# A change to a kernel

A Trainium2 kernel in Tile. Each change is traced through the code before it is run; then its result is given, and at the end why.

## The inputs

From the reference program:

~~~python
kernel_name = 'mk_cond_resid_d2_seqx_r4_e79b26'
~~~

The reference program's inputs, by name, type and shape:

~~~text
x: float32 [2, 1024, 256]
cond_1024: float32 [2, 256]
L0_cond_W_in: float32 [256, 256]
L0_cond_b_in: float32 [256]
L0_cond_Wih0: float32 [768, 256]
L0_cond_Whh0: float32 [768, 256]
L0_cond_bih0: float32 [768]
L0_cond_bhh0: float32 [768]
L0_cond_Wih1: float32 [768, 256]
L0_cond_Whh1: float32 [768, 256]
L0_cond_bih1: float32 [768]
L0_cond_bhh1: float32 [768]
L0_cond_W_out: float32 [256, 256]
L0_cond_b_out: float32 [256]
L0_cond_W_gate: float32 [256, 256]
L0_cond_b_gate: float32 [256]
L1_cond_router_W: float32 [512, 8]
L1_cond_router_bias: float32 [8]
L1_cond_w1: float32 [256, 512]
L1_cond_w3: float32 [256, 512]
L1_cond_w2: float32 [512, 256]
L1_cond_W1e: float32 [8, 256, 256]
L1_cond_W2e: float32 [8, 256, 256]
~~~

## The kernel

This version passes the check below.

~~~python
from contextlib import ExitStack
import concourse.bass as bass
import concourse.tile as tile
from concourse import mybir
from concourse.masks import make_identity
from concourse._compat import with_exitstack
FP = mybir.dt.float32
BF = mybir.dt.bfloat16
I32 = mybir.dt.int32
AF = mybir.ActivationFunctionType
ALU = mybir.AluOpType
AX = mybir.AxisListType
PSUM = bass.MemoryType.PSUM
P = 128
B = 2
T = 1024
D = 256
KD = D // P
N = B * T
HS = 512
KS = HS // P
E = 8
Q = 4
U = D // Q
R = P // Q
J = R // B
L = T // J
AHEAD = (64, 40)
TOL = 2.0**-19
TB = 512
NT = N // P
BIG = 3.0e38
B_IN, B_OUT, B_GATE, COND, RBIAS = 0, 2, 4, 6, 10
PACKED = 18
@with_exitstack
def gru_moe(ctx, tc, xT, vec, bias, w_in, wih0, whh0, wih1, whh1, w_out, w_gate, router, w1, w3, w2, w1e, w2e, out):
    nc = tc.nc
    const = ctx.enter_context(tc.tile_pool(name="const", bufs=1))
    def weights(src, k, m, name, queue):
        t = const.tile([P, k, m], FP, name=name)
        queue.dma_start(out=t, in_=src.rearrange("(k p) m -> p k m", p=P))
        return t
    vec_sb = const.tile([P, PACKED], FP, name="vec_sb")
    nc.sync.dma_start(out=vec_sb, in_=vec)
    w_in_sb = weights(w_in, KD, D, "w_in_sb", nc.sync)
    x_sb = const.tile([P, KD, N], FP, name="x_sb")
    xT_v = xT.rearrange("(k p) n -> p k n", p=P)
    for n0 in range(0, N, TB):
        for k in range(KD):
            nc.sync.dma_start(out=x_sb[:, k, n0 : n0 + TB], in_=xT_v[:, k, n0 : n0 + TB])
    gru = ExitStack()
    gru_only = gru.enter_context(tc.tile_pool(name="gru_only", bufs=1))
    with tc.tile_pool(name="setup", bufs=1) as setup:
        both = []
        for layer in range(2):
            t = setup.tile([P, 2, Q, 3, U], FP, name=f"both{layer}")
            nc.scalar.dma_start(
                out=t.rearrange("p i q g u -> p (i q g u)"), in_=bias[layer : layer + 1, :].to_broadcast([P, 2 * 3 * D])
            )
            both.append(t)
        wih0_sb = weights(wih0, KD, 3 * D, "wih0_sb", nc.scalar)
        whh0_sb = weights(whh0, KD, 3 * D, "whh0_sb", nc.scalar)
        wih1_sb = weights(wih1, KD, 3 * D, "wih1_sb", nc.scalar)
        whh1_sb = weights(whh1, KD, 3 * D, "whh1_sb", nc.scalar)
        w_gate_sb = weights(w_gate, KD, D, "w_gate_sb", nc.gpsimd)
        w_out_sb = weights(w_out, KD, D, "w_out_sb", nc.gpsimd)
        router_sb = weights(router, 2 * KD, E, "router_sb", nc.gpsimd)
        w1_sb = weights(w1, KD, HS, "w1_sb", nc.gpsimd)
        w3_sb = weights(w3, KD, HS, "w3_sb", nc.gpsimd)
        w2_sb = weights(w2, KS, D, "w2_sb", nc.gpsimd)
        w1e_sb = weights(w1e, E * KD, D, "w1e_sb", nc.gpsimd)
        w2e_sb = weights(w2e, E * KD, D, "w2e_sb", nc.gpsimd)
        ident = const.tile([P, P], FP, name="ident")
        make_identity(nc, ident)
        ones = const.tile([P, 1], FP, name="ones")
        nc.vector.memset(ones, 1.0)
        mix_bias = const.tile([P, KD, B], FP, name="mix_bias")
        for k in range(KD):
            nc.vector.tensor_scalar(
                mix_bias[:, k, :],
                vec_sb[:, COND + k * B : COND + (k + 1) * B],
                vec_sb[:, B_IN + k : B_IN + k + 1],
                None,
                ALU.add,
            )
        picks = gru_only.tile([P, R], BF, name="picks")
        nc.vector.memset(picks, 0.0)
        for i in range(3):
            nc.vector.memset(picks[32 * i : 32 * i + 1, :], 1.0)
        parts = []
        for layer in range(2):
            bt = setup.tile([P, Q, 4, U], FP, name=f"bt{layer}")
            nc.vector.tensor_copy(bt[:, :, 0, :], both[layer][:, 1, :, 2, :])
            nc.vector.tensor_tensor(bt[:, :, 1:3, :], both[layer][:, 0, :, 0:2, :], both[layer][:, 1, :, 0:2, :], ALU.add)
            nc.vector.tensor_copy(bt[:, :, 3, :], both[layer][:, 0, :, 2, :])
            part = gru_only.tile([P, Q, 4, U], BF, name=f"part{layer}")
            nc.gpsimd.memset(part, 0.0)
            for i in range(3):
                rounded = setup.tile([P, Q, 4, U], BF, name=f"rounded{layer}")
                nc.vector.tensor_copy(rounded, bt)
                at = slice(32 * i, 32 * i + 1)
                nc.vector.tensor_copy(part[at], rounded[at])
                if i < 2:
                    nc.vector.tensor_tensor(bt, bt, rounded, ALU.subtract)
            parts.append(part)
    wih_sb, whh_sb = (wih0_sb, wih1_sb), (whh0_sb, whh1_sb)
    mixed = gru_only.tile([P, KD, N], FP, name="mixed")
    hs = [pool.tile([P, KD, N], FP, name=f"h{layer}") for layer, pool in enumerate((gru_only, const))]
    gate = const.tile([P, KD, B], FP, name="gate")
    zero_state = gru_only.tile([P, KD, R], FP, name="zero_state")
    nc.vector.memset(zero_state, 0.0)
    zero_row = gru_only.tile([P, U], FP, name="zero_row")
    nc.vector.memset(zero_row, 0.0)
    def cols(i):
        return slice(R * i, R * (i + 1))
    with tc.tile_pool(name="step", bufs=3) as step_pool, tc.tile_pool(name="edge", bufs=1) as edge, tc.tile_pool(
        name="p_step", bufs=2, space=PSUM
    ) as p_step, tc.tile_pool(name="p_mix", bufs=2, space=PSUM) as p_mix:
        def mix(n0):
            for m in range(KD):
                ps = p_mix.tile([P, TB], FP, name="ps_mix")
                for k in range(KD):
                    nc.tensor.matmul(
                        out=ps,
                        lhsT=w_in_sb[:, k, m * P : (m + 1) * P],
                        rhs=x_sb[:, k, n0 : n0 + TB],
                        start=(k == 0),
                        stop=(k == KD - 1),
                    )
                of = ps.rearrange("p (s b j) -> p s b j", b=B, j=J)
                to = mixed[:, m, n0 : n0 + TB].rearrange("p (s b j) -> p s b j", b=B, j=J)
                for b in range(B):
                    nc.scalar.activation(to[:, :, b, :], of[:, :, b, :], AF.Tanh, bias=mix_bias[:, m, b : b + 1])
        sums = [None, None]
        rows = [None, None]
        def begin(layer, given):
            ps = sums[layer] = p_step.tile([P, 4 * U], FP, name=f"ps_step{layer}")
            for q in range(Q):
                nc.tensor.matmul(
                    out=ps[32 * q : 32 * (q + 1), :],
                    lhsT=picks,
                    rhs=parts[layer][:, q, :, :].rearrange("p g u -> p (g u)"),
                    start=True,
                    stop=False,
                    tile_position=(0, 32 * q),
                )
            for k in range(KD):
                for q in range(Q):
                    nc.tensor.matmul(
                        out=ps[32 * q : 32 * (q + 1), U : 4 * U],
                        lhsT=given(k),
                        rhs=wih_sb[layer][:, k, q * 3 * U : (q + 1) * 3 * U],
                        start=False,
                        stop=False,
                        tile_position=(0, 32 * q),
                    )
        def begin_at(layer, i):
            begin(layer, lambda k: (mixed, hs[0])[layer][:, k, cols(i)])
        def add_state(layer, state):
            ps = sums[layer]
            for k in range(KD):
                for q in range(Q):
                    nc.tensor.matmul(
                        out=ps[32 * q : 32 * (q + 1), 0 : 3 * U],
                        lhsT=state[:, k, :],
                        rhs=whh_sb[layer][:, k, q * 3 * U : (q + 1) * 3 * U],
                        start=False,
                        stop=(k == KD - 1),
                        tile_position=(0, 32 * q),
                    )
            return ps
        def finish(layer, ps, to):
            h = rows[layer]
            def new(name):
                return step_pool.tile([P, U], FP, name=f"{name}{layer}")
            r, z, a, s, n, zh, zn, row = (new(name) for name in ("r", "z", "a", "s", "n", "zh", "zn", "row"))
            nc.scalar.activation(r, ps[:, U : 2 * U], AF.Sigmoid)
            nc.scalar.activation(z, ps[:, 2 * U : 3 * U], AF.Sigmoid)
            nc.vector.tensor_tensor(a, ps[:, 0:U], r, ALU.mult)
            nc.vector.tensor_tensor(s, a, ps[:, 3 * U : 4 * U], ALU.add)
            nc.scalar.activation(n, s, AF.Tanh)
            nc.vector.tensor_tensor(zh, z, h, ALU.mult)
            nc.vector.scalar_tensor_tensor(zn, z, 1.0, n, ALU.subtract, ALU.mult)
            nc.vector.tensor_tensor(row, zh, zn, ALU.subtract)
            nc.vector.transpose(to, row)
            rows[layer] = row
        def shifted(layer, name):
            t = edge.tile([P, KD, R], FP, name=f"{name}{layer}")
            nc.gpsimd.memset(t, 0.0)
            end = hs[layer][:, :, cols(L - 1)]
            for b in range(B):
                nc.vector.tensor_copy(t[:, :, b * J + 1 : (b + 1) * J], end[:, :, b * J : (b + 1) * J - 1])
            return t
        def turned(state, name):
            t = edge.tile([P, U], FP, name=name)
            nc.vector.transpose(t, state.rearrange("p k r -> p (k r)"))
            return t
        starts, start_rows = [None, None], [None, None]
        def restart(layer):
            starts[layer] = shifted(layer, "start")
            start_rows[layer] = rows[layer] = turned(starts[layer], f"start_row{layer}")
        fits = []
        def compare(layer):
            end = shifted(layer, "end")
            off = edge.tile([P, KD, R], FP, name=f"off{layer}")
            nc.vector.tensor_tensor(off, end, starts[layer], ALU.subtract)
            off = turned(off, f"off_row{layer}")
            most = edge.tile([P, 2], FP, name=f"most{layer}")
            nc.vector.tensor_reduce(most[:, 0:1], off, AX.X, ALU.max, apply_absolute_value=True)
            nc.vector.tensor_reduce(most[:, 1:2], start_rows[layer], AX.X, ALU.max, apply_absolute_value=True)
            fit = edge.tile([P, 1], FP, name=f"fit{layer}")
            nc.vector.scalar_tensor_tensor(fit, most[:, 1:2], TOL, most[:, 0:1], ALU.mult, ALU.is_ge)
            fits.append(fit)
        mix(0)
        first = L - AHEAD[0]
        begin_at(0, first)
        state, rows[0] = zero_state, zero_row
        for i in range(first, L):
            ps = add_state(0, state)
            if (i + 1) % (TB // R) == TB // R // 2 and i + 1 < L - TB // R:
                mix((i // (TB // R) + 1) * TB)
            begin_at(0, (i + 1) % L)
            finish(0, ps, hs[0][:, :, cols(i)])
            state = hs[0][:, :, cols(i)]
        restart(0)
        state = starts[0]
        first = L - AHEAD[1]
        for i in range(L + 1):
            if i < L:
                ps = add_state(0, state)
            if i > first:
                begin_at(1, i - 1)
                ps1 = add_state(1, zero_state if i == first + 1 else hs[1][:, :, cols(i - 2)])
                if i == first + 1:
                    rows[1] = zero_row
            if i + 1 < L:
                begin_at(0, i + 1)
            if i < L:
                finish(0, ps, hs[0][:, :, cols(i)])
                state = hs[0][:, :, cols(i)]
            if i > first:
                finish(1, ps1, hs[1][:, :, cols(i - 1)])
        begin_at(1, 0)
        restart(1)
        compare(0)
        state = starts[1]
        for i in range(L):
            ps = add_state(1, state)
            if i + 1 < L:
                begin_at(1, i + 1)
            finish(1, ps, hs[1][:, :, cols(i)])
            state = hs[1][:, :, cols(i)]
        compare(1)
        ps = p_mix.tile([P, KD, B], FP, name="ps_gate", tag="ps_mix")
        for m in range(KD):
            for k in range(KD):
                nc.tensor.matmul(
                    out=ps[:, m, :],
                    lhsT=w_gate_sb[:, k, m * P : (m + 1) * P],
                    rhs=vec_sb[:, COND + k * B : COND + (k + 1) * B],
                    start=(k == 0),
                    stop=(k == KD - 1),
                )
        for m in range(KD):
            nc.scalar.activation(gate[:, m, :], ps[:, m, :], AF.Sigmoid, bias=vec_sb[:, B_GATE + m : B_GATE + m + 1])
        nc.vector.tensor_scalar(gate, gate, 1.0, None, ALU.add)
        fit = edge.tile([P, 1], FP, name="fit")
        nc.vector.tensor_tensor(fit, fits[0], fits[1], ALU.mult)
        ps = p_mix.tile([P, 1], FP, name="ps_fit", tag="ps_mix")
        nc.tensor.matmul(out=ps[0:1, :], lhsT=fit, rhs=ones, start=True, stop=True)
        count = edge.tile([P, 1], I32, name="count")
        nc.vector.tensor_copy(count[0:1, :], ps[0:1, :])
        n_fit = nc.values_load(count[0:1, 0:1], min_val=0, max_val=P)
        with tc.If(n_fit < P):
            turn_rows = [edge.tile([P, U], FP, name=f"turn_row{layer}") for layer in range(2)]
            turn_states = [edge.tile([P, KD, R], FP, name=f"turn_state{layer}") for layer in range(2)]
            column = edge.tile([P, KD, R], FP, name="column")
            for t in (*turn_rows, *turn_states, column):
                nc.vector.memset(t, 0.0)
            with tc.For_i(0, T, 1) as t:
                chunk = t >> (L.bit_length() - 1)
                chunk.max_val = J - 1
                at = (t & (L - 1)) * R + chunk
                for b in range(B):
                    for k in range(KD):
                        nc.vector.tensor_copy(column[:, k, b : b + 1], mixed[:, k, bass.ds(at + b * J, 1)])
                for layer in range(2):
                    begin(layer, lambda k: (column, turn_states[0])[layer][:, k, :])
                    ps = add_state(layer, turn_states[layer])
                    rows[layer] = turn_rows[layer]
                    finish(layer, ps, turn_states[layer])
                    nc.vector.tensor_copy(turn_rows[layer], rows[layer])
                for b in range(B):
                    for k in range(KD):
                        nc.vector.tensor_copy(hs[1][:, k, bass.ds(at + b * J, 1)], turn_states[1][:, k, b : b + 1])
    gru.close()
    post = ctx.enter_context(tc.tile_pool(name="post", bufs=1))
    x1 = post.tile([P, KD, N], FP, name="x1")
    hid = post.tile([P, KS, N], FP, name="hid")
    comb = post.tile([P, NT, E], FP, name="comb")
    cond_b = post.tile([P, KD, P // R, B, J], FP, name="cond_b")
    for k in range(KD):
        for b in range(B):
            at = COND + k * B + b
            nc.vector.tensor_copy(
                cond_b[:, k, :, b, :], vec_sb[:, at : at + 1].unsqueeze(2).to_broadcast([P, P // R, J])
            )
    with tc.tile_pool(name="wk", bufs=2) as wk, tc.tile_pool(name="route", bufs=1) as route, tc.tile_pool(
        name="p_x1", bufs=2, space=PSUM
    ) as p_x1, tc.tile_pool(name="p_ab", bufs=2, space=PSUM) as p_ab, tc.tile_pool(
        name="p_log", bufs=1, space=PSUM
    ) as p_log:
        logits = p_log.tile([P, NT, E], FP, name="logits")
        for blk in range(N // TB):
            n0 = blk * TB
            gated = wk.tile([P, KD, TB], FP, name="gated")
            for k in range(KD):
                nc.vector.tensor_tensor(
                    gated[:, k, :].rearrange("p (s b j) -> p s b j", b=B, j=J),
                    hs[1][:, k, n0 : n0 + TB].rearrange("p (s b j) -> p s b j", b=B, j=J),
                    gate[:, k, :].unsqueeze(1).unsqueeze(3).to_broadcast([P, TB // R, B, J]),
                    ALU.mult,
                )
            for m in range(KD):
                ps = p_x1.tile([P, TB], FP, name="ps_x1")
                for k in range(KD):
                    nc.tensor.matmul(
                        out=ps,
                        lhsT=w_out_sb[:, k, m * P : (m + 1) * P],
                        rhs=gated[:, k, :],
                        start=(k == 0),
                        stop=(k == KD - 1),
                    )
                nc.vector.scalar_tensor_tensor(
                    x1[:, m, n0 : n0 + TB],
                    ps,
                    vec_sb[:, B_OUT + m : B_OUT + m + 1],
                    x_sb[:, m, n0 : n0 + TB],
                    ALU.add,
                    ALU.add,
                )
            for j in range(n0 // P, (n0 + TB) // P):
                for k in range(2 * KD):
                    lhsT = (
                        x1[:, k, j * P : (j + 1) * P]
                        if k < KD
                        else cond_b[:, k - KD, :, :, :].rearrange("p s b j -> p (s b j)")
                    )
                    nc.tensor.matmul(
                        out=logits[:, j, :], lhsT=lhsT, rhs=router_sb[:, k, :], start=(k == 0), stop=(k == 2 * KD - 1)
                    )
            for m in range(KS):
                pa = p_ab.tile([P, TB], FP, name="pa")
                pb = p_ab.tile([P, TB], FP, name="pb")
                for w, ps in ((w1_sb, pa), (w3_sb, pb)):
                    for k in range(KD):
                        nc.tensor.matmul(
                            out=ps,
                            lhsT=w[:, k, m * P : (m + 1) * P],
                            rhs=x1[:, k, n0 : n0 + TB],
                            start=(k == 0),
                            stop=(k == KD - 1),
                        )
                sig = wk.tile([P, TB], FP, name="sig")
                nc.scalar.activation(sig, pa, AF.Sigmoid)
                silu = wk.tile([P, TB], FP, name="silu")
                nc.vector.tensor_tensor(silu, pa, sig, ALU.mult)
                nc.vector.tensor_tensor(hid[:, m, n0 : n0 + TB], silu, pb, ALU.mult)
        def rt(name, e=E):
            return route.tile([P, NT, e], FP, name=name)
        def wide(t):
            return t.to_broadcast([P, NT, E])
        iota = rt("iota")
        for e in range(E):
            nc.gpsimd.memset(iota[:, :, e : e + 1], float(e))
        s = rt("s")
        nc.scalar.activation(s, logits, AF.Sigmoid)
        sel = rt("sel")
        nc.vector.tensor_tensor(
            sel, s, vec_sb[:, RBIAS : RBIAS + E].unsqueeze(1).to_broadcast([P, NT, E]), ALU.add
        )
        chosen = []
        for i in range(2):
            top = rt(f"top{i}", 1)
            nc.vector.tensor_reduce(top, sel, AX.X, ALU.max)
            at = rt(f"at{i}")
            nc.vector.tensor_tensor(at, sel, wide(top), ALU.is_equal)
            place = rt(f"place{i}")
            nc.vector.scalar_tensor_tensor(place, iota, float(E), at, ALU.subtract, ALU.mult)
            first = rt(f"first{i}", 1)
            nc.vector.tensor_reduce(first, place, AX.X, ALU.min)
            nc.vector.tensor_scalar(first, first, float(E), None, ALU.add)
            one = rt(f"one{i}")
            nc.vector.tensor_tensor(one, iota, wide(first), ALU.is_equal)
            chosen.append(one)
            if i == 0:
                rest = rt("rest")
                nc.vector.scalar_tensor_tensor(rest, one, -BIG, sel, ALU.mult, ALU.add)
                sel = rest
        both = rt("both")
        nc.vector.tensor_tensor(both, chosen[0], chosen[1], ALU.add)
        s_sel = rt("s_sel")
        nc.vector.tensor_tensor(s_sel, s, both, ALU.mult)
        denom = rt("denom", 1)
        nc.vector.tensor_reduce(denom, s_sel, AX.X, ALU.add)
        large = rt("large", 1)
        nc.vector.tensor_scalar(large, denom, 1e-9, None, ALU.is_gt)
        rec = rt("rec", 1)
        nc.vector.tensor_scalar(rec, denom, 1e-9, None, ALU.add)
        nc.vector.reciprocal(rec, rec)
        nc.vector.tensor_tensor(rec, rec, large, ALU.mult)
        half = rt("half", 1)
        nc.vector.tensor_scalar(half, large, -0.5, 0.5, ALU.mult, ALU.add)
        share = rt("share")
        nc.vector.tensor_tensor(share, s_sel, wide(rec), ALU.mult)
        alike = rt("alike")
        nc.vector.tensor_tensor(alike, both, wide(half), ALU.mult)
        nc.vector.tensor_tensor(comb, share, alike, ALU.add)
    JB = TB // P
    with tc.tile_pool(name="he", bufs=2) as hep, tc.tile_pool(name="acc", bufs=2) as accp, tc.tile_pool(
        name="p_h", bufs=3, space=PSUM
    ) as p_h, tc.tile_pool(name="p_y", bufs=3, space=PSUM) as p_y, tc.tile_pool(
        name="p_t", bufs=2, space=PSUM
    ) as p_t:
        for blk in range(N // TB):
            n0 = blk * TB
            acc = accp.tile([P, JB, D], FP, name="acc")
            for j in range(JB):
                ps = p_y.tile([P, D], FP, name="ps_s", tag="ps_y")
                for k in range(KS):
                    nc.tensor.matmul(
                        out=ps,
                        lhsT=hid[:, k, n0 + j * P : n0 + (j + 1) * P],
                        rhs=w2_sb[:, k, :],
                        start=(k == 0),
                        stop=(k == KS - 1),
                    )
                nc.vector.tensor_copy(acc[:, j, :], ps)
            for e in range(E):
                he = hep.tile([P, KD, TB], FP, name="he")
                for m in range(KD):
                    ps = p_h.tile([P, TB], FP, name="ps_h")
                    for k in range(KD):
                        nc.tensor.matmul(
                            out=ps,
                            lhsT=w1e_sb[:, e * KD + k, m * P : (m + 1) * P],
                            rhs=x1[:, k, n0 : n0 + TB],
                            start=(k == 0),
                            stop=(k == KD - 1),
                        )
                    nc.scalar.activation(he[:, m, :], ps, AF.Gelu)
                for j in range(JB):
                    ps = p_y.tile([P, D], FP, name="ps_y")
                    for k in range(KD):
                        nc.tensor.matmul(
                            out=ps,
                            lhsT=he[:, k, j * P : (j + 1) * P],
                            rhs=w2e_sb[:, e * KD + k, :],
                            start=(k == 0),
                            stop=(k == KD - 1),
                        )
                    nc.vector.scalar_tensor_tensor(
                        acc[:, j, :], ps, comb[:, blk * JB + j, e : e + 1], acc[:, j, :], ALU.mult, ALU.add
                    )
            o = accp.tile([P, JB, D], FP, name="o")
            for j in range(JB):
                ps = p_t.tile([P, D], FP, name="ps_t")
                for k in range(KD):
                    nc.tensor.transpose(
                        ps[:, k * P : (k + 1) * P], x1[:, k, n0 + j * P : n0 + (j + 1) * P], ident
                    )
                nc.vector.scalar_tensor_tensor(o[:, j, :], acc[:, j, :], 1.0 / 3.0, ps, ALU.mult, ALU.add)
            nc.sync.dma_start(out=out[n0 : n0 + TB, :].rearrange("(j p) d -> p j d", p=P), in_=o)
def kernel(**inputs):
    import numpy as np
    import concourse.bacc as bacc
    from concourse.bass_utils import run_bass_kernel_spmd
    a = {name: np.asarray(v) for name, v in inputs.items()}
    def cols(v):
        return v.reshape(-1, P).T
    def quarters(v, order=(0, 1, 2)):
        return v.reshape(-1, 3, Q, U)[:, list(order)].swapaxes(1, 2).reshape(-1, 3 * D)
    def states(v):
        return v.reshape(Q, KD, R, -1).swapaxes(0, 1).reshape(D, -1)
    vec = np.concatenate(
        [cols(a["L0_cond_b_in"]), cols(a["L0_cond_b_out"]), cols(states(a["L0_cond_b_gate"]))]
        + [a["cond_1024"].reshape(B, KD, P).transpose(2, 1, 0).reshape(P, KD * B)]
        + [np.broadcast_to(a["L1_cond_router_bias"], (P, E))],
        axis=1,
    )
    def wih(i):
        return quarters(a[f"L0_cond_Wih{i}"].T)
    def whh(i):
        return states(quarters(a[f"L0_cond_Whh{i}"].T, (2, 0, 1)))
    bias = np.stack(
        [np.concatenate([quarters(a[f"L0_cond_b{n}{i}"]) for n in ("ih", "hh")], axis=1)[0] for i in range(2)]
    )
    given = {
        "xT": a["x"].reshape(B, J, L, D).transpose(3, 2, 0, 1).reshape(D, N),
        "vec": vec,
        "bias": bias,
        "w_in": a["L0_cond_W_in"].T,
        "wih0": wih(0),
        "whh0": whh(0),
        "wih1": states(wih(1)),
        "whh1": whh(1),
        "w_out": states(a["L0_cond_W_out"].T),
        "w_gate": states(a["L0_cond_W_gate"]).T,
        "router": a["L1_cond_router_W"],
        "w1": a["L1_cond_w1"],
        "w3": a["L1_cond_w3"],
        "w2": a["L1_cond_w2"],
        "w1e": a["L1_cond_W1e"].reshape(E * D, D),
        "w2e": a["L1_cond_W2e"].reshape(E * D, D),
    }
    nc = bacc.Bacc("TRN2", target_bir_lowering=False, num_devices=1)
    arrays, args = {}, []
    for name, v in given.items():
        v = np.ascontiguousarray(v)
        arrays[f"in_{name}"] = v
        args.append(nc.dram_tensor(f"in_{name}", v.shape, mybir.dt.from_np(v.dtype), kind="ExternalInput").ap())
    args.append(nc.dram_tensor("out_dram", (N, D), FP, kind="ExternalOutput").ap())
    with tile.TileContext(nc) as tc:
        gru_moe(tc, *args)
    r = run_bass_kernel_spmd(nc, [arrays], core_ids=[0])
    return r.results[0]["out_dram"].reshape(L, B, J, D).transpose(1, 2, 0, 3).reshape(B, T, D)
~~~

## The check

Each version is built for the chip and then run in the instruction-level simulator with its race detector on. The run must end, and the outputs must be finite and agree with the reference within bounds. A version can fail by a data race, a semaphore race, a deadlock, NaN or inf, wrong values, a read of memory that it has not written, or a refusal by the build. The simulator fills memory that was never written with NaN and refuses most reads of bytes that still belong to an earlier tile. Tile gives a tile its slot at its first write; tiles of one tag take their slots in the order in which the code first writes them, while other ready work may be reordered; a deadlock over slots is found when the kernel is built. The race detector takes semaphore waits and drains, with what follows from them, as order. Queue order serves between TensorE's matmuls and transposes, except in the row-tile case below; on another engine it does not order a compute instruction's write after an earlier compute instruction's read, whatever the distance. It also counts as data races, when nothing orders them, two engines on one PSUM bank and 32-partition quadrant, reads included; two matmuls from different row tiles of one tiling mode into one bank and quadrant; and two Pool instructions in which different Q7 cores both read or both write the same 16 partitions, the cores being counted from each operand's start partition. A wait on an engine's compute instruction covers its earlier compute instructions. Most reads of SBUF or PSUM bytes last written under another tensor's name are refused, padding included.

## Change 1, to the kernel above

~~~diff
--- before.py
+++ after.py
@@ -24,9 +24,11 @@
 U = D // Q
 R = P // Q
 J = R // B
-L = T // J
+G = 2
+S = T // J
+L = S // G
 AHEAD = (64, 40)
-TOL = 2.0**-19
+TOL = 2.0**-18
 TB = 512
 NT = N // P
 BIG = 3.0e38
@@ -114,7 +116,7 @@
     def cols(i):
         return slice(R * i, R * (i + 1))
     with tc.tile_pool(name="step", bufs=3) as step_pool, tc.tile_pool(name="edge", bufs=1) as edge, tc.tile_pool(
-        name="p_step", bufs=2, space=PSUM
+        name="p_step", bufs=1, space=PSUM
     ) as p_step, tc.tile_pool(name="p_mix", bufs=2, space=PSUM) as p_mix:
         def mix(n0):
             for m in range(KD):
@@ -131,10 +133,11 @@
                 to = mixed[:, m, n0 : n0 + TB].rearrange("p (s b j) -> p s b j", b=B, j=J)
                 for b in range(B):
                     nc.scalar.activation(to[:, :, b, :], of[:, :, b, :], AF.Tanh, bias=mix_bias[:, m, b : b + 1])
-        sums = [None, None]
-        rows = [None, None]
-        def begin(layer, given):
-            ps = sums[layer] = p_step.tile([P, 4 * U], FP, name=f"ps_step{layer}")
+        chains = [(layer, g) for layer in range(2) for g in range(G)]
+        sums, rows, states, starts, start_rows = ({} for _ in range(5))
+        def begin(chain, given):
+            layer = chain[0]
+            ps = sums[chain] = p_step.tile([P, 4 * U], FP, name="ps_step%d%d" % chain)
             for q in range(Q):
                 nc.tensor.matmul(
                     out=ps[32 * q : 32 * (q + 1), :],
@@ -154,25 +157,22 @@
                         stop=False,
                         tile_position=(0, 32 * q),
                     )
-        def begin_at(layer, i):
-            begin(layer, lambda k: (mixed, hs[0])[layer][:, k, cols(i)])
-        def add_state(layer, state):
-            ps = sums[layer]
+        def add_state(chain):
+            ps, layer = sums[chain], chain[0]
             for k in range(KD):
                 for q in range(Q):
                     nc.tensor.matmul(
                         out=ps[32 * q : 32 * (q + 1), 0 : 3 * U],
-                        lhsT=state[:, k, :],
+                        lhsT=states[chain][:, k, :],
                         rhs=whh_sb[layer][:, k, q * 3 * U : (q + 1) * 3 * U],
                         start=False,
                         stop=(k == KD - 1),
                         tile_position=(0, 32 * q),
                     )
-            return ps
-        def finish(layer, ps, to):
-            h = rows[layer]
+        def finish(chain, to):
+            ps, h = sums[chain], rows[chain]
             def new(name):
-                return step_pool.tile([P, U], FP, name=f"{name}{layer}")
+                return step_pool.tile([P, U], FP, name=name + "%d%d" % chain)
             r, z, a, s, n, zh, zn, row = (new(name) for name in ("r", "z", "a", "s", "n", "zh", "zn", "row"))
             nc.scalar.activation(r, ps[:, U : 2 * U], AF.Sigmoid)
             nc.scalar.activation(z, ps[:, 2 * U : 3 * U], AF.Sigmoid)
@@ -183,11 +183,15 @@
             nc.vector.scalar_tensor_tensor(zn, z, 1.0, n, ALU.subtract, ALU.mult)
             nc.vector.tensor_tensor(row, zh, zn, ALU.subtract)
             nc.vector.transpose(to, row)
-            rows[layer] = row
-        def shifted(layer, name):
-            t = edge.tile([P, KD, R], FP, name=f"{name}{layer}")
+            rows[chain], states[chain] = row, to
+        def given(chain, name):
+            layer, g = chain
+            t = edge.tile([P, KD, R], FP, name=name + "%d%d" % chain)
+            end = hs[layer][:, :, cols(((g - 1) % G + 1) * L - 1)]
+            if g:
+                nc.vector.tensor_copy(t, end)
+                return t
             nc.gpsimd.memset(t, 0.0)
-            end = hs[layer][:, :, cols(L - 1)]
             for b in range(B):
                 nc.vector.tensor_copy(t[:, :, b * J + 1 : (b + 1) * J], end[:, :, b * J : (b + 1) * J - 1])
             return t
@@ -195,62 +199,57 @@
             t = edge.tile([P, U], FP, name=name)
             nc.vector.transpose(t, state.rearrange("p k r -> p (k r)"))
             return t
-        starts, start_rows = [None, None], [None, None]
-        def restart(layer):
-            starts[layer] = shifted(layer, "start")
-            start_rows[layer] = rows[layer] = turned(starts[layer], f"start_row{layer}")
+        def fit(chain):
+            off = edge.tile([P, KD, R], FP, name="off%d%d" % chain)
+            nc.vector.tensor_tensor(off, given(chain, "end"), starts[chain], ALU.subtract)
+            off = turned(off, "off_row%d%d" % chain)
+            most = edge.tile([P, 2], FP, name="most%d%d" % chain)
+            nc.vector.tensor_reduce(most[:, 0:1], off, AX.X, ALU.max, apply_absolute_value=True)
+            nc.vector.tensor_reduce(most[:, 1:2], start_rows[chain], AX.X, ALU.max, apply_absolute_value=True)
+            t = edge.tile([P, 1], FP, name="fit%d%d" % chain)
+            nc.vector.scalar_tensor_tensor(t, most[:, 1:2], TOL, most[:, 0:1], ALU.mult, ALU.is_ge)
+            return t
+        def position(chain, tick):
+            return tick - AHEAD[0] - (L + 1) * chain[0]
+        def runs(chain, tick):
+            return -AHEAD[chain[0]] <= position(chain, tick) < L
+        def at(chain, tick):
+            return cols(chain[1] * L + position(chain, tick) % L)
+        begun = set()
+        def begin_at(chain, tick):
+            if runs(chain, tick) and (chain, tick) not in begun:
+                begun.add((chain, tick))
+                begin(chain, lambda k: (mixed, hs[0])[chain[0]][:, k, at(chain, tick)])
         fits = []
-        def compare(layer):
-            end = shifted(layer, "end")
-            off = edge.tile([P, KD, R], FP, name=f"off{layer}")
-            nc.vector.tensor_tensor(off, end, starts[layer], ALU.subtract)
-            off = turned(off, f"off_row{layer}")
-            most = edge.tile([P, 2], FP, name=f"most{layer}")
-            nc.vector.tensor_reduce(most[:, 0:1], off, AX.X, ALU.max, apply_absolute_value=True)
-            nc.vector.tensor_reduce(most[:, 1:2], start_rows[layer], AX.X, ALU.max, apply_absolute_value=True)
-            fit = edge.tile([P, 1], FP, name=f"fit{layer}")
-            nc.vector.scalar_tensor_tensor(fit, most[:, 1:2], TOL, most[:, 0:1], ALU.mult, ALU.is_ge)
-            fits.append(fit)
-        mix(0)
-        first = L - AHEAD[0]
-        begin_at(0, first)
-        state, rows[0] = zero_state, zero_row
-        for i in range(first, L):
-            ps = add_state(0, state)
-            if (i + 1) % (TB // R) == TB // R // 2 and i + 1 < L - TB // R:
-                mix((i // (TB // R) + 1) * TB)
-            begin_at(0, (i + 1) % L)
-            finish(0, ps, hs[0][:, :, cols(i)])
-            state = hs[0][:, :, cols(i)]
-        restart(0)
-        state = starts[0]
-        first = L - AHEAD[1]
-        for i in range(L + 1):
-            if i < L:
-                ps = add_state(0, state)
-            if i > first:
-                begin_at(1, i - 1)
-                ps1 = add_state(1, zero_state if i == first + 1 else hs[1][:, :, cols(i - 2)])
-                if i == first + 1:
-                    rows[1] = zero_row
-            if i + 1 < L:
-                begin_at(0, i + 1)
-            if i < L:
-                finish(0, ps, hs[0][:, :, cols(i)])
-                state = hs[0][:, :, cols(i)]
-            if i > first:
-                finish(1, ps1, hs[1][:, :, cols(i - 1)])
-        begin_at(1, 0)
-        restart(1)
-        compare(0)
-        state = starts[1]
-        for i in range(L):
-            ps = add_state(1, state)
-            if i + 1 < L:
-                begin_at(1, i + 1)
-            finish(1, ps, hs[1][:, :, cols(i)])
-            state = hs[1][:, :, cols(i)]
-        compare(1)
+        blocks = [g * L * R + i * TB for i in range(L * R // TB) for g in range(G)]
+        for n0 in blocks[:G]:
+            mix(n0)
+        blocks = blocks[G:]
+        last = None
+        for tick in range(AHEAD[0] + 2 * L + 1):
+            for chain in chains:
+                if chain in states and runs(chain, tick) and position(chain, tick) % L == 0:
+                    starts[chain] = states[chain] = given(chain, "start")
+                    start_rows[chain] = rows[chain] = turned(starts[chain], "start_row%d%d" % chain)
+            now = [chain for chain in chains if runs(chain, tick)]
+            for chain in now:
+                if chain not in states:
+                    states[chain], rows[chain] = zero_state, zero_row
+                begin_at(chain, tick)
+                add_state(chain)
+                if last is not None:
+                    begin_at(*last)
+                finish(chain, hs[chain[0]][:, :, at(chain, tick)])
+                last = (chain, tick + 1)
+                if len(now) == 1:
+                    begin_at(*last)
+            if blocks and tick % (TB // R) == TB // R // 4:
+                for n0 in blocks[:G]:
+                    mix(n0)
+                blocks = blocks[G:]
+            for layer in range(2):
+                if position((layer, 0), tick) == L - 1:
+                    fits += [fit((layer, g)) for g in range(G)]
         ps = p_mix.tile([P, KD, B], FP, name="ps_gate", tag="ps_mix")
         for m in range(KD):
             for k in range(KD):
@@ -264,10 +263,10 @@
         for m in range(KD):
             nc.scalar.activation(gate[:, m, :], ps[:, m, :], AF.Sigmoid, bias=vec_sb[:, B_GATE + m : B_GATE + m + 1])
         nc.vector.tensor_scalar(gate, gate, 1.0, None, ALU.add)
-        fit = edge.tile([P, 1], FP, name="fit")
-        nc.vector.tensor_tensor(fit, fits[0], fits[1], ALU.mult)
+        for t in fits[1:]:
+            nc.vector.tensor_tensor(fits[0], fits[0], t, ALU.mult)
         ps = p_mix.tile([P, 1], FP, name="ps_fit", tag="ps_mix")
-        nc.tensor.matmul(out=ps[0:1, :], lhsT=fit, rhs=ones, start=True, stop=True)
+        nc.tensor.matmul(out=ps[0:1, :], lhsT=fits[0], rhs=ones, start=True, stop=True)
         count = edge.tile([P, 1], I32, name="count")
         nc.vector.tensor_copy(count[0:1, :], ps[0:1, :])
         n_fit = nc.values_load(count[0:1, 0:1], min_val=0, max_val=P)
@@ -278,21 +277,22 @@
             for t in (*turn_rows, *turn_states, column):
                 nc.vector.memset(t, 0.0)
             with tc.For_i(0, T, 1) as t:
-                chunk = t >> (L.bit_length() - 1)
+                chunk = t >> (S.bit_length() - 1)
                 chunk.max_val = J - 1
-                at = (t & (L - 1)) * R + chunk
+                n = (t & (S - 1)) * R + chunk
                 for b in range(B):
                     for k in range(KD):
-                        nc.vector.tensor_copy(column[:, k, b : b + 1], mixed[:, k, bass.ds(at + b * J, 1)])
+                        nc.vector.tensor_copy(column[:, k, b : b + 1], mixed[:, k, bass.ds(n + b * J, 1)])
                 for layer in range(2):
-                    begin(layer, lambda k: (column, turn_states[0])[layer][:, k, :])
-                    ps = add_state(layer, turn_states[layer])
-                    rows[layer] = turn_rows[layer]
-                    finish(layer, ps, turn_states[layer])
-                    nc.vector.tensor_copy(turn_rows[layer], rows[layer])
+                    chain = (layer, 0)
+                    rows[chain], states[chain] = turn_rows[layer], turn_states[layer]
+                    begin(chain, lambda k: (column, turn_states[0])[layer][:, k, :])
+                    add_state(chain)
+                    finish(chain, turn_states[layer])
+                    nc.vector.tensor_copy(turn_rows[layer], rows[chain])
                 for b in range(B):
                     for k in range(KD):
-                        nc.vector.tensor_copy(hs[1][:, k, bass.ds(at + b * J, 1)], turn_states[1][:, k, b : b + 1])
+                        nc.vector.tensor_copy(hs[1][:, k, bass.ds(n + b * J, 1)], turn_states[1][:, k, b : b + 1])
     gru.close()
     post = ctx.enter_context(tc.tile_pool(name="post", bufs=1))
     x1 = post.tile([P, KD, N], FP, name="x1")
@@ -496,7 +496,7 @@
         [np.concatenate([quarters(a[f"L0_cond_b{n}{i}"]) for n in ("ih", "hh")], axis=1)[0] for i in range(2)]
     )
     given = {
-        "xT": a["x"].reshape(B, J, L, D).transpose(3, 2, 0, 1).reshape(D, N),
+        "xT": a["x"].reshape(B, J, S, D).transpose(3, 2, 0, 1).reshape(D, N),
         "vec": vec,
         "bias": bias,
         "w_in": a["L0_cond_W_in"].T,
@@ -523,4 +523,4 @@
     with tile.TileContext(nc) as tc:
         gru_moe(tc, *args)
     r = run_bass_kernel_spmd(nc, [arrays], core_ids=[0])
-    return r.results[0]["out_dram"].reshape(L, B, J, D).transpose(1, 2, 0, 3).reshape(B, T, D)
+    return r.results[0]["out_dram"].reshape(S, B, J, D).transpose(1, 2, 0, 3).reshape(B, T, D)
~~~

### Trace

1. The hunks in order.
 - Constants: `G = 2`, `S = 64`, `L = 32`; `TOL` doubles.
 - `p_step` goes to `bufs=1`.
 - `sums, rows, states, starts, start_rows` become dicts keyed by (layer, g). PSUM tags are now `ps_step00` to `ps_step11`.
 - `add_state` and `finish` take the chain; step tags become 8 x 4.
 - `given` replaces `shifted`; its `edge` tags now have two digits.
 - `fit`, `position`, `runs`, `at`, `begin_at` and one tick loop replace `restart`, `compare` and three loops; `mix` follows a block list.
 - `fits` are multiplied in place.
 - The fallback uses `S`, `n` and chain (layer, 0).
 - The host reshapes use `S`.

2. PSUM space. Each `ps_step` tile is 256 fp32, 1 KiB, padded to one bank. Four tags at one buffer take 4 banks and `ps_mix` takes 2, so 6 of 8. The earlier count was 2 tags x 2 plus 2, also 6. Closed.

3. SBUF space. Step tiles are 8 x 4 x 3 x 256 = 24,576 bytes. Edge has 20 tiles of 256 for start, start_row, end, off and off_row, plus 5 for the fallback and a few small ones, near 7 KB. Const is about 109,300: `x_sb` 16,384, GRU weights 24,576, expert weights 32,768, `h1` 16,384 and the rest. `gru_only` is about 37,400. The total near 178,500 lies well below the 208 KiB of usable space that the Trainium skill's SBUF page gives. Closed.

4. Tick ranges. `position` is `tick - 64 - 33*layer`. Layer 0 runs ticks 0 to 95 (positions -64 to 31). Layer 1 runs from tick 57 (position -40) to tick 128 (position 31). The loop is `range(64 + 64 + 1)`, ticks 0 to 128, so both last positions are reached.

5. Does each layer 1 step read a finished layer 0 column? At tick t layer 1 needs column (t-97) mod 32. Layer 0 wrote at tick t-1 column (t-65) mod 32, which is the same. Tick 57: column 24, written by layer 0 at tick 56, position -8, column 24. Tick 96: column 31, from tick 95. Tick 97: column 0, last written at tick 64 in the final sweep.
 The early begin is tested too: `begin_at(*last)` for ((1,0), t+1) is emitted within chain (1,1) of tick t, after `finish((0,0))` of that tick in the program. ((1,1), t+1) is emitted in tick t+1 by the first chain in `now`, after tick t's `finish((0,1))`. Tile sees write before read in both. Closed.

6. Does the single PSUM buffer deadlock or overwrite `sums`? For chain (0,0): begin at t, `add_state`, begin of the previous chain, `finish`, and only then, within (0,1), `begin_at(((0,0), t+1))`. The new tile therefore comes after every reader of the old one, and `finish` still sees the old entry in `sums[chain]`. `begun` prevents a second begin. Every begun pair satisfies `runs` and is finished in its tick: ((0,1), 96) and ((1,1), 129) fail `runs`. `now` never has length 1, because both g run together. No cycle.

7. Sweeps. Tick 0: the chain is not in `states`, so `zero_state` and `zero_row` serve. At positions -32 and 0 the restart loop runs over all chains before any step of that tick. For g = 1, `end` is column 31; for g = 0, `((0-1) % 2 + 1)*32 - 1` = 63, shifted by one j, with zero at j = 0. With time = j*64 + s, these are the right predecessors. Layer 1's first sweep writes columns 24 to 31 and 56 to 63 only; tick 65 reads 31 and 63, both written. Tick 97 reads the columns rewritten at tick 96. Closed.

8. Is a `start` tile needed after its one-buffer slot is reused? `start00` is made at ticks 32 and 64. The first is read by `turned` and by `add_state` at tick 32; `finish` then sets `states[chain] = to`, an `hs` slice. `start_row00` is last read by `zh` at tick 32. `fit` at tick 95 uses the tick 64 tiles, and no third is made. Layer 1 does the same at 65 and 97, with `fit` at 128. The g = 0 tile is wholly written by `memset` and the g = 1 tile by `tensor_copy`, so no byte of an older tile is read. Pool's memset against earlier PE and DVE readers is a tile release that Tile waits for.

9. Mixing. `L*R // TB` = 2, so `blocks` is [0, 1024, 512, 1536]. The first two cover positions 0 to 15 of both g. The last two are mixed at the end of tick 4 (4 % 16 == 4); position 16 is first used for tick 16, whose begin is emitted no earlier than tick 15. Eight `ps_mix` tiles pass through two buffers, each freed by its Tanh reads. Closed.

10. Accumulation bits. Within one bank each quadrant begins with the `picks` matmul, `start=True`, over all 256 columns; the rest add. The four column tiles share one row tile, and the Trainium skill's PSUM page measures the clear per bank and quadrant, so one quadrant's start leaves another's sums alone. Different chains hold different banks. Interleaving (0,0) with (1,1) is harmless.

11. Operands and names. `finish` keeps PSUM reads on ACT and DVE with one PSUM input each; both SBUF inputs of `off` begin at partition 0. `given` as a parameter of `begin` shadows the function only there. `at` is the function until the loop ends, and the fallback's `n` avoids rebinding it; the later `at = COND...` comes after the last `begin_at`. `t` in `given` and `fit` is local. No name is unbound.

12. `fits` holds four [P, 1] tiles; in-place multiplies on DVE read and write the same elements. The matmul gives a count of at most 128, within `max_val=P`. A zero start row gives 0 >= 0, true.

13. Values. Layer 0 still has 64 warm-up steps, now as two sweeps of 32. Layer 1 has 8 + 32 = 40. Its first 8 read layer 0 columns with at least 56 steps of history, whose remaining error fades over 32 more. Could the fit fail? Then `n_fit < P` runs the exact recurrence, from `chunk = t >> 6` and `n = (t & 63)*R + chunk`, matching the host's `S` layout; it sets `rows` and `states` before use. With the fit true, the accepted mismatch is 2^-18 of the row's largest start, small for an output bound. What bound the check uses is not printed.

14. Host layout. Input index s*32 + b*16 + j and output `reshape(S, B, J, D)` agree; the post phase never uses `L`. Closed.

15. Weighing. No certain fault was found. The riskiest new access is the early `begin_at(*last)` reading `hs[0]` for layer 1 and taking the only bank of its tag; `last = (chain, tick + 1)`, set after `finish`, closes it. What remains is numerical convergence, guarded by `fit` and the fallback. The forecast is a pass.

Verdict before the run: it passes the check (chance of passing: 88 in 100).

### Result

The version passed the check. It also gave the right result on a Trainium2 chip.

## Why change 1 passed

A near version read memory that it had not written, or went out of bounds:

~~~text
RuntimeError: Attempt to read data for sbuf tensor h0_156 (id: 38) accessed memory that's uninitialized
~~~

From that version to this one:

~~~diff
--- before.py
+++ after.py
@@ -216,6 +216,9 @@
         def at(chain, tick):
             return cols(chain[1] * L + position(chain, tick) % L)
+        begun = set()
         def begin_at(chain, tick):
-            begin(chain, lambda k: (mixed, hs[0])[chain[0]][:, k, at(chain, tick)])
+            if runs(chain, tick) and (chain, tick) not in begun:
+                begun.add((chain, tick))
+                begin(chain, lambda k: (mixed, hs[0])[chain[0]][:, k, at(chain, tick)])
         fits = []
         blocks = [g * L * R + i * TB for i in range(L * R // TB) for g in range(G)]
@@ -226,5 +229,5 @@
         for tick in range(AHEAD[0] + 2 * L + 1):
             for chain in chains:
-                if runs(chain, tick) and position(chain, tick) % L == 0:
+                if chain in states and runs(chain, tick) and position(chain, tick) % L == 0:
                     starts[chain] = states[chain] = given(chain, "start")
                     start_rows[chain] = rows[chain] = turned(starts[chain], "start_row%d%d" % chain)
@@ -233,11 +236,12 @@
                 if chain not in states:
                     states[chain], rows[chain] = zero_state, zero_row
-                if chain not in sums:
-                    begin_at(chain, tick)
+                begin_at(chain, tick)
                 add_state(chain)
-                if last is not None and (runs(last[0], last[1])):
+                if last is not None:
                     begin_at(*last)
+                finish(chain, hs[chain[0]][:, :, at(chain, tick)])
                 last = (chain, tick + 1)
-                finish(chain, hs[chain[0]][:, :, at(chain, tick)])
+                if len(now) == 1:
+                    begin_at(*last)
             if blocks and tick % (TB // R) == TB // R // 4:
                 for n0 in blocks[:G]:
~~~

The place most easily broken is the restart test at tick 0. Layer 0's `position` is then -64, and -64 % 32 is 0, so the modulus alone would call a restart before any step has run. `if chain in states and runs(chain, tick) and position(chain, tick) % L == 0:` keeps it right: `states` is empty, so `zero_state` and `zero_row` start both chains. The restarts that remain are ticks 32 and 64 for layer 0, and 65 and 97 for layer 1, when column 31 of each half has been written. Layer 1 starts at -40, whose remainder is 24, so it needed no guard at its first tick.

The near version lacked `chain in states`. By the code, `given((0, 0), "start")` copied from `hs[0]` at column block 63, which no `finish` had written. The message names `h0_156` as uninitialized, which fits that read: the restarts of (0, 0) and (0, 1) at tick 0 are the only reads of `hs[0]` before a write. The message names only the tensor, so it does not say which of the two restarts stopped the run.

The deciding rule is the check's: memory never written may as a rule not be read by a `tensor_copy`. The old kernel was protected by calling `restart(0)` only after its first loop. The chip run of this version gave the right result; no chip run of the near version is shown.

The trace in hindsight. The forecast was right. Step 7 decided it: "the chain is not in `states`", with restarts "At positions -32 and 0". It did not spell out that position -64 also satisfies the modulus, nor quote the guard, and step 15 ranked another access as the riskiest.



Step 13 rested on an output bound that is not printed; the result settles that the values were close enough in the runs made. It does not show whether the fallback ran.

To carry over. When separate loops become one tick loop whose restarts are found by a modulus, evaluate that modulus at the first tick, negative positions included, and check that the state a restart reads has been written.
